# A change to a kernel

A Trainium2 kernel in Tile for eight cores. Each change is traced through the code before it is run; then its result is given, and at the end why.

## The inputs

From the reference program:

~~~python
kernel_name = 'mk_flamingo_gated_d2_seqx_r8_d5ba0e'
~~~

The reference program's inputs, by name, type and shape, before any split over the cores:

~~~text
x: bfloat16 [32, 64, 512]
ctx_4096: bfloat16 [32, 64, 512]
g_xattn: bfloat16 [2]
g_ffn: bfloat16 [2]
L0_xattn_Wq: bfloat16 [64, 64]
L0_xattn_bq: bfloat16 [64]
L0_xattn_Wk: bfloat16 [64, 64]
L0_xattn_bk: bfloat16 [64]
L0_xattn_Wv: bfloat16 [64, 64]
L0_xattn_bv: bfloat16 [64]
L0_xattn_Wo: bfloat16 [64, 64]
L0_xattn_bo: bfloat16 [64]
L0_ffn_route_w: bfloat16 [8, 512]
L0_ffn_A: bfloat16 [8, 16, 512]
L0_ffn_Bw: bfloat16 [8, 512, 16]
L1_xattn_Wq: bfloat16 [1536, 512]
L1_xattn_Wk: bfloat16 [384, 512]
L1_xattn_Wv: bfloat16 [384, 512]
L1_xattn_Wo: bfloat16 [512, 1536]
L1_ffn_router_w: bfloat16 [512, 16]
L1_ffn_router_b: bfloat16 [16]
L1_ffn_router_bias: bfloat16 [16]
L1_ffn_ew1: bfloat16 [16, 512, 128]
L1_ffn_eb1: bfloat16 [16, 128]
L1_ffn_ew2: bfloat16 [16, 512, 128]
L1_ffn_eb2: bfloat16 [16, 128]
L1_ffn_ew3: bfloat16 [16, 128, 512]
L1_ffn_eb3: bfloat16 [16, 512]
L1_ffn_sw1: bfloat16 [512, 256]
L1_ffn_sb1: bfloat16 [256]
L1_ffn_sw2: bfloat16 [512, 256]
L1_ffn_sb2: bfloat16 [256]
L1_ffn_sw3: bfloat16 [256, 512]
L1_ffn_sb3: bfloat16 [512]
~~~

## The kernel

This version passes the check below.

~~~python
import concourse.bass as bass
import concourse.tile as tile
from concourse import mybir
F = mybir.dt.float32
B = mybir.dt.bfloat16
A = mybir.AluOpType
ACT = mybir.ActivationFunctionType
X = mybir.AxisListType.X
BIG = -1.0e30
NS = 8
def input_shard_spec():
    r = ("core_a", "core_b", "hbm")
    return {"x": (r, None, None), "ctx_4096": (r, None, None)}
def windows(t, p0, p1, start, nblk, blk, width):
    v = t[p0:p1, start:start + width]
    ap = v.ap
    return bass.AP(v.tensor, v.offset, [ap[0], (blk, nblk), (1, width)])
def kernel(tc, ins, outs):
    nc = tc.nc
    V, S, G, T, SP = nc.vector, nc.scalar, nc.gpsimd, nc.tensor, nc.sync
    out = outs[0]
    from contextlib import ExitStack
    with ExitStack() as es:
        cp = es.enter_context(tc.sbuf_pool(name="const", bufs=1))
        wk = es.enter_context(tc.sbuf_pool(name="work", bufs=2))
        ps = es.enter_context(tc.psum_pool(name="ps", bufs=1))
        cur = [0]
        def bank():
            return ps.tile([128, 512], F, name="bank", tag=f"a{cur[0]}", bufs=4)
        def tbank():
            return ps.tile([128, 8, 128], B, name="tbank", tag=f"a{cur[0]}", bufs=4)
        share = {"qT": "kbd", "oT": "qbd", "pexp": "vm", "vT": "kpm", "pT": "kpm", "gb": "md", "x2": "xg", "rd": "ee0", "x3": "ee0", "x3T": "xT0", "vS": "ee1", "on": "ee2"}
        def wt(shape, dt, name, bufs=1):
            return wk.tile(shape, dt, name=name, tag=f"{share.get(name, name)}_{cur[0]}", bufs=bufs)
        with tc.block(schedule_with_timeline_sim=True):
            xb = cp.tile([128, 2, 512], B, name="xb")
            cb = cp.tile([128, 2, 512], B, name="cb")
            x_v = ins["x"].rearrange("(g b) c d -> (b c) g d", b=2)
            c_v = ins["ctx_4096"].rearrange("(g b) c d -> (b c) g d", b=2)
            w0 = cp.tile([64, 4, 64], B, name="w0")
            b0 = cp.tile([4, 64], B, name="b0")
            gts = cp.tile([128, 4], B, name="gts")
            SP.dma_start(out=xb[:], in_=x_v)
            S.dma_start(out=cb[:], in_=c_v)
            SP.dma_start(out=w0[:, 1, :], in_=ins["L0_xattn_Wk"][:, :])
            S.dma_start(out=w0[:, 0, :], in_=ins["L0_xattn_Wq"][:, :])
            SP.dma_start(out=b0[1:2, :], in_=ins["L0_xattn_bk"][:].unsqueeze(0))
            S.dma_start(out=b0[0:1, :], in_=ins["L0_xattn_bq"][:].unsqueeze(0))
            SP.dma_start(out=b0[2:3, :], in_=ins["L0_xattn_bv"][:].unsqueeze(0))
            S.preload_act_table_set("natural_log_exp_and_others")
            SP.dma_start(out=w0[:, 2, :], in_=ins["L0_xattn_Wv"][:, :])
            SP.dma_start(out=w0[:, 3, :], in_=ins["L0_xattn_Wo"][:, :])
            SP.dma_start(out=b0[3:4, :], in_=ins["L0_xattn_bo"][:].unsqueeze(0))
            SP.dma_start(out=gts[:, 0:2], in_=ins["g_xattn"][:].partition_broadcast(128))
            SP.dma_start(out=gts[:, 2:4], in_=ins["g_ffn"][:].partition_broadcast(128))
            rw0 = cp.tile([8, 512], B, name="rw0")
            SP.dma_start(out=rw0[:], in_=ins["L0_ffn_route_w"][:, :])
            bwn = cp.tile([128, 4, 8, 16], B, name="bwn")
            bwl = cp.tile([128, 8, 64], B, name="bwl")
            SP.dma_start(out=bwl[:], in_=ins["L0_ffn_Bw"].rearrange("e (p k) r -> p e (k r)", k=4))
            at = cp.tile([128, 4, 128], B, name="at")
            SP.dma_start_transpose(out=at[:], in_=ins["L0_ffn_A"].rearrange("e r d -> (e r) d"))
            ctxT = cp.tile([128, 4, 256], B, name="ctxT")
            SP.dma_start_transpose(out=ctxT[:], in_=ins["ctx_4096"].rearrange("b c d -> (b c) d"))
            rbias = cp.tile([128, 16], B, name="rbias")
            SP.dma_start(out=rbias[:], in_=ins["L1_ffn_router_bias"][:].partition_broadcast(128))
            rbc = cp.tile([16, 1], B, name="rbc")
            SP.dma_start(out=rbc[:], in_=ins["L1_ffn_router_bias"][:].unsqueeze(1))
            wkT = cp.tile([128, 4, 384], B, name="wkT")
            SP.dma_start_transpose(out=wkT[:], in_=ins["L1_xattn_Wk"][:, :])
            wvT = cp.tile([128, 4, 384], B, name="wvT")
            SP.dma_start_transpose(out=wvT[:], in_=ins["L1_xattn_Wv"][:, :])
            wqT = cp.tile([128, 4, 1536], B, name="wqT", tag="wqT")
            SP.dma_start_transpose(out=wqT[:], in_=ins["L1_xattn_Wq"][:, :])
            woT = cp.tile([128, 12, 512], B, name="woT", tag="woT")
            SP.dma_start_transpose(out=woT[:], in_=ins["L1_xattn_Wo"][:, :])
            rw1 = cp.tile([128, 4, 16], B, name="rw1")
            SP.dma_start(out=rw1[:], in_=ins["L1_ffn_router_w"].rearrange("(p k) e -> p k e", k=4))
            rb = cp.tile([128, 16], B, name="rb")
            SP.dma_start(out=rb[:], in_=ins["L1_ffn_router_b"][:].partition_broadcast(128))
            ebn = cp.tile([18, 2, 128], B, name="ebn")
            for i in (0, 1):
                SP.dma_start(out=ebn[0:16, i, :], in_=ins[f"L1_ffn_eb{i+1}"][:, :])
                SP.dma_start(out=ebn[16:18, i, :], in_=ins[f"L1_ffn_sb{i+1}"][:].rearrange("(a b) -> a b", b=128))
            eb3 = cp.tile([17, 512], B, name="eb3")
            SP.dma_start(out=eb3[0:16, :], in_=ins["L1_ffn_eb3"][:, :])
            SP.dma_start(out=eb3[16:17, :], in_=ins["L1_ffn_sb3"][:].unsqueeze(0))
            sw = [cp.tile([128, 4, 256], B, name=f"sw{i}") for i in (1, 2)]
            for i in (0, 1):
                SP.dma_start(out=sw[i][:], in_=ins[f"L1_ffn_sw{i+1}"].rearrange("(p k) i -> p k i", k=4))
            sw3 = cp.tile([128, 2, 512], B, name="sw3")
            SP.dma_start(out=sw3[:], in_=ins["L1_ffn_sw3"].rearrange("(c p) d -> p c d", p=128))
            ew12 = [cp.tile([128, NS, 4, 128], B, name=f"ew{i+1}") for i in (0, 1)]
            ew3 = cp.tile([128, NS, 512], B, name="ew3")
            def load_expert(e, t1, t2, t3):
                for i, t in ((0, t1), (1, t2)):
                    SP.dma_start(out=t, in_=ins[f"L1_ffn_ew{i+1}"][bass.ds(e, 1)].rearrange("e (p k) i -> p (e k) i", k=4))
                SP.dma_start(out=t3, in_=ins["L1_ffn_ew3"][bass.ds(e, 1)].rearrange("e i d -> i (e d)"))
            ident = cp.tile([128, 128], B, name="ident")
            G.memset(ident[:], 1.0)
            G.affine_select(out=ident[:], in_=ident[:], pattern=[[-1, 128]], compare_op=A.is_equal, fill=0.0, base=0, channel_multiplier=1)
            m32 = cp.tile([32, 47], B, name="m32")
            G.memset(m32[:], 0.0)
            G.affine_select(out=m32[:], in_=m32[:], pattern=[[1, 47]], compare_op=A.is_ge, fill=BIG, base=0, channel_multiplier=-1)
            G.affine_select(out=m32[:], in_=m32[:], pattern=[[-1, 47]], compare_op=A.is_ge, fill=BIG, base=15, channel_multiplier=1)
            zer = cp.tile([128, 128], B, name="zer")
            G.memset(zer[:], 0.0)
            hblk = cp.tile([128, 4, 32], B, name="hblk")
            dblk = cp.tile([128, 4, 8], B, name="dblk")
            G.memset(hblk[:], 0.0)
            G.memset(dblk[:], 0.0)
            mask = cp.tile([128, 47], B, name="mask")
            negi = cp.tile([128, 32], B, name="negi")
            for j in range(4):
                r = slice(32 * j, 32 * j + 32)
                G.memset(hblk[r, j, :], 1.0)
                G.memset(dblk[r, j, :], 1.0)
            hmask = cp.tile([128, 4], F, name="hmask")
            gmask = cp.tile([128, 4], F, name="gmask")
            epsT = cp.tile([128, 1], F, name="epsT")
            def consts():
                V.memset(epsT[:], 1e-5)
                V.tensor_reduce(out=hmask[:], in_=ident[:].rearrange("p (q h d) -> p h q d", q=4, d=8), op=A.add, axis=mybir.AxisListType.XY)
                V.tensor_reduce(out=gmask[:], in_=ident[:].rearrange("p (g r) -> p g r", g=4), op=A.add, axis=X)
                for j in range(4):
                    r = slice(32 * j, 32 * j + 32)
                    V.tensor_copy(out=mask[r, :], in_=m32[:])
                    V.tensor_scalar(out=negi[r, :], in0=ident[r, r], scalar1=-1.0, scalar2=None, op0=A.mult)
            tg = cp.tile([128, 4], F, name="tg")
            w0T = cp.tile([128, 4, 128], B, name="w0T")
            G.memset(w0T[:], 0.0)
            bia = cp.tile([128, 4], F, name="bia")
            bkm = cp.tile([128, 4], F, name="bkm")
            def w0_prep():
                pw, pw2 = bank(), bank()
                for i in (1, 0):
                    for h in range(2):
                        T.matmul(pw[64 * h:64 * h + 64, 64 * i:64 * i + 64], lhsT=w0[:, i, :], rhs=ident[0:64, 0:64], start=True, stop=True, tile_position=(0, 64 * h))
                for h in range(2):
                    r = slice(64 * h, 64 * h + 64)
                    V.tensor_copy(out=w0T[r, 0:2, r], in_=pw[r, 0:128].rearrange("p (a b) -> p a b", a=2))
                for h in range(2):
                    T.matmul(pw2[64 * h:64 * h + 64, 256:260], lhsT=b0[:], rhs=ident[0:4, 0:4], start=True, stop=True, tile_position=(0, 64 * h))
                for i in (2, 3):
                    for h in range(2):
                        T.matmul(pw2[64 * h:64 * h + 64, 64 * i:64 * i + 64], lhsT=w0[:, i, :], rhs=ident[0:64, 0:64], start=True, stop=True, tile_position=(0, 64 * h))
                V.tensor_copy(out=bia[:], in_=pw2[:, 256:260])
                V.tensor_scalar(out=bkm[:], in0=gmask[:], scalar1=bia[:, 1:2], scalar2=None, op0=A.mult)
                for h in range(2):
                    r = slice(64 * h, 64 * h + 64)
                    V.tensor_copy(out=w0T[r, 2:4, r], in_=pw2[r, 128:256].rearrange("p (a b) -> p a b", a=2))
            ebT = cp.tile([128, 2, 18], F, name="ebT")
            hid = cp.tile([128, 4, 4, 128], B, name="hid")
            kT = cp.tile([96, 4, 4, 128], B, name="kT")
            SC = 8.0 ** -0.5
            RS = 96.0 ** -0.5
            mrep = mask[:].unsqueeze(1)
            mine = [cp.tile([128, 512], B, name=f"mine{P}") for P in range(2)]
            tbo = cp.tile([128, 1], F, name="tbo")
            rT = cp.tile([128, 4, 8], B, name="rT")
            bwT = cp.tile([128, 4, 128], B, name="bwT")
            def gate_prep():
                eg = cp.tile([128, 4], F, name="eg")
                V.tensor_scalar(out=eg[:], in0=gts[:], scalar1=20.0, scalar2=-20.0, op0=A.min, op1=A.max)
                S.activation(out=eg[:], in_=eg[:], func=ACT.Exp, scale=2.0)
                V.tensor_scalar(out=eg[:], in0=eg[:], scalar1=1.0, scalar2=None, op0=A.add)
                V.reciprocal(out=eg[:], in_=eg[:])
                V.tensor_scalar(out=tg[:], in0=eg[:], scalar1=-2.0, scalar2=1.0, op0=A.mult, op1=A.add)
                V.tensor_tensor(out=tbo[:], in0=bia[:, 3:4], in1=tg[:, 0:1], op=A.mult)
            def ffn_prep():
                pr = tbank()
                V.tensor_copy(out=bwn[:], in_=bwl[:].rearrange("p e (k r) -> p k e r", k=4))
                for k in range(4):
                    T.transpose(pr[:, 4 + (k // 2), 64 * (k % 2):64 * (k % 2) + 8], rw0[:, 128 * k:128 * k + 128], ident[0:8, 0:8])
                    T.transpose(pr[:, k, :], bwn[:, k, :, :].rearrange("p e r -> p (e r)"), ident[:])
                V.tensor_copy(out=bwT[:].rearrange("p a b -> p (a b)").rearrange("p (o k) -> p k o", k=4), in_=pr[:, 0:4, :])
                for k in range(4):
                    V.tensor_copy(out=rT[:, k, :], in_=pr[:, 4 + (k // 2), 64 * (k % 2):64 * (k % 2) + 8])
            def layernorm(src):
                st = wt([128, 6], F, "st", 2)
                mv = wt([128, 2], F, "mv", 2)
                rs = wt([128, 1], F, "rs", 2)
                xn = wt([128, 512], B, "xn")
                V.bn_stats(out=st[:], in_=src)
                V.bn_aggr(out=mv[:], in_=st[:])
                S.activation(out=rs[:], in_=mv[:, 1:2], func=ACT.Ln, bias=epsT[:])
                S.activation(out=rs[:], in_=rs[:], func=ACT.Exp, scale=-0.5)
                V.tensor_scalar(out=xn[:], in0=src, scalar1=mv[:, 0:1], scalar2=rs[:], op0=A.subtract, op1=A.mult)
                return xn
            def layernorm_v(src):
                st = wt([128, 6], F, "st", 2)
                mv = wt([128, 2], F, "mv", 2)
                hv = wt([128, 1], F, "hv")
                y = wt([128, 2], F, "ny")
                xn = wt([128, 512], B, "xn")
                I = mybir.dt.int32
                V.bn_stats(out=st[:], in_=src)
                V.bn_aggr(out=mv[:], in_=st[:])
                V.tensor_scalar(out=hv[:], in0=mv[:, 1:2], scalar1=1e-5, scalar2=None, op0=A.add)
                V.tensor_scalar(out=y[:, 0:1].bitcast(I), in0=hv[:].bitcast(I), scalar1=1, scalar2=None, op0=A.logical_shift_right)
                V.tensor_scalar(out=y[:, 0:1].bitcast(I), in0=y[:, 0:1].bitcast(I), scalar1=-1, scalar2=0x5F3759DF, op0=A.mult, op1=A.add)
                V.tensor_scalar(out=hv[:], in0=hv[:], scalar1=-0.5, scalar2=None, op0=A.mult)
                for _ in range(4):
                    V.tensor_scalar(out=y[:, 1:2], in0=y[:, 0:1], scalar1=y[:, 0:1], scalar2=hv[:], op0=A.mult, op1=A.mult)
                    V.scalar_tensor_tensor(out=y[:, 0:1], in0=y[:, 1:2], scalar=1.5, in1=y[:, 0:1], op0=A.add, op1=A.mult)
                V.tensor_scalar(out=xn[:], in0=src, scalar1=mv[:, 0:1], scalar2=y[:, 0:1], op0=A.subtract, op1=A.mult)
                return xn
            def l0_attn(P):
                xn0 = xn0s[P]
                x1 = wt([128, 512], F, "x1")
                kp = wt([128, 576], B, "kp")
                vp = wt([128, 576], B, "vp")
                qp = wt([128, 560], B, "qp")
                md = wt([128, 4, 560], B, "md")
                kpm = wt([128, 4, 576], B, "kpm")
                qpm = wt([128, 4, 560], B, "qpm")
                for t in (kp, vp):
                    G.memset(t[:, 0:8], 0.0)
                    G.memset(t[:, 520:576], 0.0)
                G.memset(qp[:, 0:15], 0.0)
                G.memset(qp[:, 527:560], 0.0)
                G.memset(kpm[:, :, 0:8], 0.0)
                G.memset(kpm[:, :, 520:576], 0.0)
                G.memset(md[:, :, 0:15], 0.0)
                G.memset(md[:, :, 527:560], 0.0)
                pk, pv, pq = bank(), bank(), bank()
                T.matmul(pk[:], lhsT=w0T[:, 1, :], rhs=cb[:, P, :], start=True, stop=True)
                for g in range(4):
                    S.activation(out=kpm[:, g, 8:520], in_=pk[:], func=ACT.Identity, bias=bkm[:, g:g + 1], scale=gmask[:, g:g + 1])
                    if g == 1:
                        S.activation(out=kp[:, 8:520], in_=pk[:], func=ACT.Identity, bias=bia[:, 1:2])
                T.matmul(pq[:], lhsT=w0T[:, 0, :], rhs=xn0[:], start=True, stop=True)
                V.tensor_scalar(out=qp[:, 15:527], in0=pq[:], scalar1=bia[:, 0:1], scalar2=SC, op0=A.add, op1=A.mult)
                T.matmul(pv[:], lhsT=w0T[:, 2, :], rhs=cb[:, P, :], start=True, stop=True)
                kbd = wt([128, 18, 4, 32], B, "kbd")
                vm = wt([128, 18, 4, 32], B, "vm")
                qbd = wt([128, 16, 4, 32], B, "qbd")
                for h in range(4):
                    V.tensor_scalar(out=qbd[:, :, h, :], in0=qp[:, 15:527].rearrange("p (a b) -> p a b", b=32), scalar1=hmask[:, h:h + 1], scalar2=None, op0=A.mult)
                S.activation(out=vp[:, 8:520], in_=pv[:], func=ACT.Identity, bias=bia[:, 2:3])
                mx = wt([128, 4, 16], B, "mx")
                def s_stage(g):
                    for u in range(2):
                        sp = bank()
                        T.matmul(sp[:, 0:376], lhsT=ident[:], rhs=mrep.to_broadcast([128, 8, 47]), start=True, stop=False, skip_group_check=True)
                        for i in range(8):
                            ii = 8 * u + i
                            T.matmul(sp[:, 47 * i:47 * i + 47], lhsT=qbd[:, ii, :, :].rearrange("p a b -> p (a b)"),
                                     rhs=kpm[:, g, 32 * ii:32 * ii + 47], start=False, stop=(i == 7), skip_group_check=True)
                        us = slice(8 * u, 8 * u + 8)
                        V.tensor_reduce(out=mx[:, g, us], in_=sp[:, 0:376].rearrange("p (i s) -> p i s", s=47), op=A.max, axis=X)
                        G.tensor_tensor(out=md[:, g, 15 + 256 * u:271 + 256 * u].rearrange("p (a b) -> p a b", b=32), in0=mx[:, g, us].unsqueeze(2).to_broadcast([128, 8, 32]),
                                        in1=negi[:].unsqueeze(1).to_broadcast([128, 8, 32]), op=A.mult)
                def expand_k():
                    for h in range(4):
                        V.tensor_scalar(out=kbd[:, :, h, :], in0=kp[:].rearrange("p (a b) -> p a b", b=32), scalar1=hmask[:, h:h + 1], scalar2=None, op0=A.mult)
                def expand_q(g):
                    V.tensor_scalar(out=qpm[:, g, :], in0=qp[:], scalar1=gmask[:, g:g + 1], scalar2=None, op0=A.mult)
                def expand_v():
                    for h in range(4):
                        V.tensor_scalar(out=vm[:, :, h, :], in0=vp[:].rearrange("p (a b) -> p a b", b=32), scalar1=hmask[:, h:h + 1], scalar2=None, op0=A.mult)
                def t_stage(g):
                    ee = wt([128, 17, 47], B, f"ee{g}")
                    for j0, n in ((0, 8), (8, 9)):
                        st = bank()
                        T.matmul(st[:, 0:47 * n], lhsT=ident[:], rhs=mrep.to_broadcast([128, n, 47]), start=True, stop=False, skip_group_check=True)
                        for i in range(n):
                            j = j0 + i
                            T.matmul(st[:, 47 * i:47 * i + 47], lhsT=kbd[:, j, :, :].rearrange("p a b -> p (a b)"),
                                     rhs=qpm[:, g, 32 * j:32 * j + 47], start=False, stop=False, skip_group_check=True)
                        T.matmul(st[:, 0:47 * n], lhsT=hblk[:].rearrange("p a b -> p (a b)"), rhs=windows(md[:, g, :], 0, 128, 32 * j0, n, 32, 47), start=False, stop=True, skip_group_check=True)
                        S.activation(out=ee[:, j0:j0 + n, :].rearrange("p a b -> p (a b)"), in_=st[:, 0:47 * n], func=ACT.Exp)
                    return ee
                def v_stage(g, ee):
                    r = slice(32 * g, 32 * g + 32)
                    for j in range(17):
                        lo, hi = max(0, 32 * j - 15), min(512, 32 * j + 32)
                        o = 32 * j - 15
                        T.matmul(num[r, lo:hi], lhsT=vT[:, j, r], rhs=ee[:, j, lo - o:hi - o], start=False, stop=(j == 16), skip_group_check=True, tile_position=(0, 32 * g))
                    db = dblk[:].rearrange("p a b -> p (a b)")
                    T.matmul(den[r, :], lhsT=db, rhs=ee[:, 0:16, 15:47], start=True, stop=False, skip_group_check=True, tile_position=(0, 32 * g))
                    T.matmul(den[r, :].rearrange("p (a b) -> p a b", b=32)[:, :, 17:32], lhsT=db, rhs=ee[:, 1:17, 0:15], start=False, stop=True, skip_group_check=True, tile_position=(0, 32 * g))
                yield
                s_stage(0)
                yield
                expand_k()
                expand_q(0)
                s_stage(1)
                yield
                es_ = [t_stage(0)]
                yield
                expand_q(1)
                s_stage(2)
                yield
                es_.append(t_stage(1))
                yield
                expand_q(2)
                s_stage(3)
                yield
                es_.append(t_stage(2))
                yield
                expand_q(3)
                expand_v()
                vT = wt([128, 17, 128], B, "vT")
                for j0, n in ((0, 8), (8, 8), (16, 1)):
                    pt = tbank()
                    for j in range(n):
                        T.transpose(pt[:, j, :], vm[:, j0 + j, :, :].rearrange("p a b -> p (a b)"), ident[:])
                    S.copy(out=vT[:, j0:j0 + n, :], in_=pt[:, 0:n, :])
                yield
                es_.append(t_stage(3))
                xg = wt([128, 512], F, "xg")
                G.tensor_scalar(out=xg[:], in0=xb[:, P, :], scalar1=tbo[:], scalar2=None, op0=A.add)
                yield
                num, den = bank(), bank()
                T.matmul(num[:], lhsT=zer[:], rhs=cb[:, 0, :], start=True, stop=False, skip_group_check=True)
                for g in range(4):
                    v_stage(g, es_[g])
                    yield
                rd = wt([128, 512], F, "rd")
                S.activation(out=rd[:], in_=den[:], func=ACT.Ln)
                S.activation(out=rd[:], in_=rd[:], func=ACT.Exp, scale=-1.0)
                on = wt([128, 512], B, "on")
                V.tensor_tensor(out=on[:], in0=num[:], in1=rd[:], op=A.mult)
                po = bank()
                T.matmul(po[:], lhsT=w0T[:, 3, :], rhs=on[:], start=True, stop=True)
                V.scalar_tensor_tensor(out=x1[:], in0=po[:], scalar=tg[:, 0:1], in1=xg[:], op0=A.mult, op1=A.add)
                return x1
            def l0_ffn(P, x1):
                x2 = wt([128, 512], F, "x2")
                xn1 = layernorm(x1[:])
                pt = tbank()
                for k in range(4):
                    T.transpose(pt[:, k, :], xn1[:, 128 * k:128 * k + 128], ident[:])
                yield
                xT = wt([128, 4, 128], B, "xT0")
                V.tensor_copy(out=xT[:], in_=pt[:, 0:4, :])
                ph = bank()
                for k in range(4):
                    T.matmul(ph[:, 128:136], lhsT=xT[:, k, :], rhs=rT[:, k, :], start=(k == 0), stop=(k == 3))
                ph2 = bank()
                for k in range(4):
                    T.matmul(ph2[:, 0:128], lhsT=xT[:, k, :], rhs=at[:, k, :], start=(k == 0), stop=(k == 3))
                lg = wt([128, 8], F, "lg")
                V.tensor_copy(out=lg[:], in_=ph[:, 128:136])
                m1 = wt([128, 1], F, "m1")
                V.tensor_reduce(out=m1[:], in_=lg[:], op=A.max, axis=X)
                rw = wt([128, 8], F, "rw")
                V.scalar_tensor_tensor(out=rw[:], in0=lg[:], scalar=m1[:], in1=lg[:], op0=A.is_equal, op1=A.mult)
                wh = wt([128, 8, 16], B, "wh")
                V.tensor_tensor(out=wh[:], in0=ph2[:, 0:128].rearrange("p (e r) -> p e r", r=16), in1=rw[:].unsqueeze(2).to_broadcast([128, 8, 16]), op=A.mult)
                yield
                pt2 = tbank()
                T.transpose(pt2[:, 0, :], wh[:].rearrange("p a b -> p (a b)"), ident[:])
                whT = wt([128, 128], B, "whT")
                V.tensor_copy(out=whT[:], in_=pt2[:, 0, :])
                py = bank()
                T.matmul(py[:], lhsT=whT[:], rhs=bwT[:].rearrange("p a b -> p (a b)"), start=True, stop=True)
                V.scalar_tensor_tensor(out=x2[:], in0=py[:], scalar=tg[:, 2:3], in1=x1[:], op0=A.mult, op1=A.add)
                return x2
            def ctx_prep():
                V.tensor_copy(out=hid[:, :, :, 0:64], in_=ctxT[:].rearrange("p k (b s) -> p k b s", b=4))
                for v2 in range(2):
                    pk = bank()
                    for vv in range(2):
                        kv = 2 * v2 + vv
                        for k in range(4):
                            T.matmul(pk[0:96, 256 * vv:256 * vv + 256], lhsT=wkT[:, k, 96 * kv:96 * kv + 96], rhs=ctxT[:, k, :], start=(k == 0), stop=(k == 3))
                    S.copy(out=kT[:, 2 * v2:2 * v2 + 2, :, 0:64], in_=pk[0:96, :].rearrange("p (v b s) -> p v b s", v=2, b=4))
            def l1_attn(P, x2):
                x3 = wt([128, 512], F, "x3")
                xn2 = layernorm(x2[:])
                b0_ = 2 * P
                pt = tbank()
                for k in range(4):
                    T.transpose(pt[:, k, :], xn2[:, 128 * k:128 * k + 128], ident[:])
                V.tensor_copy(out=hid[:, :, b0_:b0_ + 2, 64:128], in_=pt[:, 0:4, :].rearrange("p k (b s) -> p k b s", b=2))
                yield
                lat = hid[:, :, b0_:b0_ + 2, 64:128]
                qT = wt([96, 2, 16, 64], B, "qT")
                vS = wt([128, 2, 384], B, "vS")
                pk = bank()
                for kv in range(4):
                    for k in range(4):
                        T.matmul(pk[0:96, 128 * kv:128 * kv + 128], lhsT=wkT[:, k, 96 * kv:96 * kv + 96], rhs=lat[:, k], start=(k == 0), stop=(k == 3))
                S.copy(out=kT[:, :, b0_:b0_ + 2, 64:128], in_=pk[0:96, :].rearrange("p (v b s) -> p v b s", v=4, b=2))
                for h4 in range(4):
                    pq = bank()
                    for hh in range(4):
                        h = 4 * h4 + hh
                        for k in range(4):
                            T.matmul(pq[0:96, 128 * hh:128 * hh + 128], lhsT=wqT[:, k, 96 * h:96 * h + 96], rhs=lat[:, k], start=(k == 0), stop=(k == 3))
                    (S.copy if h4 % 2 else V.tensor_copy)(out=qT[:, :, 4 * h4:4 * h4 + 4, :].rearrange("p b h q -> p h b q"), in_=pq[0:96, :].rearrange("p (h b q) -> p h b q", h=4, b=2))
                    yield
                for b in range(2):
                    pv = bank()
                    for k in range(4):
                        T.matmul(pv[:, 0:384], lhsT=hid[:, k, b0_ + b, :], rhs=wvT[:, k, :], start=(k == 0), stop=(k == 3))
                    (S.copy if b % 2 else V.tensor_copy)(out=vS[:, b, :], in_=pv[:, 0:384])
                oT = wt([128, 12, 128], B, "oT")
                pexps = wt([128, 2, 8, 128], B, "pexp")
                pTs = wt([128, 2, 8, 128], B, "pT")
                for b in range(2):
                    pexp, pT = pexps[:, b], pTs[:, b]
                    sm = wt([128, 8], F, "sm", 2)
                    nm = wt([128, 8], F, "nm", 2)
                    ri = wt([128, 8], F, "ri", 2)
                    yield
                    for u in range(2):
                        sc = bank()
                        for i in range(4):
                            ii = 4 * u + i
                            kv, hf = ii // 2, ii % 2
                            T.matmul(sc[:, 128 * i:128 * i + 128], lhsT=qT[:, b, 4 * kv + 2 * hf:4 * kv + 2 * hf + 2, :].rearrange("p h q -> p (h q)"),
                                     rhs=kT[:, kv, b0_ + b, :], start=True, stop=True)
                        us = slice(4 * u, 4 * u + 4)
                        V.tensor_reduce(out=nm[:, us], in_=sc[:].rearrange("p (i s) -> p i s", s=128), op=A.max, axis=X)
                        V.tensor_scalar(out=nm[:, us], in0=nm[:, us], scalar1=-RS, scalar2=None, op0=A.mult)
                        for i in range(4):
                            S.activation(out=pexp[:, 4 * u + i, :], in_=sc[:, 128 * i:128 * i + 128], func=ACT.Exp, scale=RS, bias=nm[:, 4 * u + i:4 * u + i + 1], accum_out=sm[:, 4 * u + i:4 * u + i + 1])
                        V.reciprocal(out=ri[:, us], in_=sm[:, us])
                        V.tensor_tensor(out=pexp[:, us, :], in0=pexp[:, us, :], in1=ri[:, us].unsqueeze(2).to_broadcast([128, 4, 128]), op=A.mult)
                    yield
                    pt = tbank()
                    for i in range(8):
                        T.transpose(pt[:, i, :], pexp[:, i, :], ident[:])
                    V.tensor_copy(out=pT, in_=pt[:])
                    segs = ((0, 0, 96, 0), (0, 96, 32, 1), (1, 0, 64, 1), (1, 64, 64, 2), (2, 0, 32, 2), (2, 32, 32, 3), (2, 64, 64, 3))
                    yield
                    for k2 in range(2):
                        po = bank()
                        for kv in (2 * k2, 2 * k2 + 1):
                            pr4 = pT[:, 2 * kv:2 * kv + 2, :].rearrange("p a (g q) -> p (a g) q", g=2)
                            used = [0, 0, 0, 0]
                            for c, p0, n, g in segs:
                                col = 96 * kv + used[g]
                                used[g] += n
                                cc = 3 * (kv - 2 * k2) + c
                                T.matmul(po[p0:p0 + n, 64 * cc:64 * cc + 64], lhsT=vS[:, b, col:col + n], rhs=pr4[:, g, :], start=True, stop=True, tile_position=(0, p0), skip_group_check=True)
                        (S.copy if k2 else V.tensor_copy)(out=oT[:, 6 * k2:6 * k2 + 6, 64 * b:64 * b + 64], in_=po[:, 0:384].rearrange("p (c q) -> p c q", q=64))
                yield
                py = bank()
                for c in range(12):
                    T.matmul(py[:], lhsT=oT[:, c, :], rhs=woT[:, c, :], start=(c == 0), stop=(c == 11))
                V.scalar_tensor_tensor(out=x3[:], in0=py[:], scalar=tg[:, 1:2], in1=x2[:], op0=A.mult, op1=A.add)
                return x3
            perm = cp.tile([18, 18], B, name="perm")
            idx = cp.tile([1, 17], mybir.dt.int32, name="idx")
            def rank_prep():
                tri = cp.tile([16, 16], F, name="tri")
                io = cp.tile([16, 16], F, name="io")
                ic = cp.tile([16, 1], B, name="ic")
                G.memset(tri[:], 1.0)
                G.affine_select(out=tri[:], in_=tri[:], pattern=[[-1, 16]], compare_op=A.is_gt, fill=0.0, base=0, channel_multiplier=1)
                G.iota(io[:], pattern=[[1, 16]], base=0, channel_multiplier=0, allow_small_or_imprecise_dtypes=True)
                G.iota(ic[:], pattern=[[0, 1]], base=0, channel_multiplier=1, allow_small_or_imprecise_dtypes=True)
                rbf = cp.tile([16, 1], F, name="rbf")
                c1 = cp.tile([16, 16], F, name="c1")
                c2 = cp.tile([16, 16], F, name="c2")
                rk = cp.tile([16, 1], F, name="rk")
                V.tensor_copy(out=rbf[:], in_=rbc[:])
                V.tensor_scalar(out=c1[:], in0=rbias[0:16, :], scalar1=rbf[:], scalar2=None, op0=A.is_gt)
                V.scalar_tensor_tensor(out=c2[:], in0=rbias[0:16, :], scalar=rbf[:], in1=tri[:], op0=A.is_equal, op1=A.mult)
                V.tensor_tensor(out=c1[:], in0=c1[:], in1=c2[:], op=A.add)
                V.tensor_reduce(out=rk[:], in_=c1[:], op=A.add, axis=X)
                V.tensor_copy(out=perm[:], in_=ident[0:18, 0:18])
                V.tensor_scalar(out=perm[0:16, 0:16], in0=io[:], scalar1=rk[:], scalar2=None, op0=A.is_equal)
                bf = cp.tile([1, 16], F, name="bf")
                m8 = cp.tile([1, 8], F, name="m8b")
                V.tensor_copy(out=bf[:], in_=rbias[0:1, :])
                V.max(out=m8[:], in_=bf[:])
                V.tensor_scalar(out=m8[:, 1:2], in0=m8[:, 1:2], scalar1=-1.01, scalar2=None, op0=A.add)
                V.tensor_scalar(out=bf[:], in0=bf[:], scalar1=m8[:, 1:2], scalar2=None, op0=A.is_ge)
                cn = cp.tile([1, 1], F, name="cn")
                V.tensor_reduce(out=cn[:], in_=bf[:], op=A.add, axis=X)
                V.tensor_copy(out=idx[:, 16:17], in_=cn[:])
                pi = bank()
                T.matmul(pi[0:1, 0:16], lhsT=ic[:], rhs=perm[0:16, 0:16], start=True, stop=True)
                V.tensor_copy(out=idx[:, 0:16], in_=pi[0:1, 0:16])
                for s in range(NS):
                    e = nc.values_load(idx[0:1, s:s + 1], engines={mybir.EngineType.SP}, min_val=0, max_val=15)
                    load_expert(e, ew12[0][:, s], ew12[1][:, s], ew3[:, s, :])
            def moe_prep():
                pb = bank()
                for i in (0, 1):
                    T.matmul(pb[:, 18 * i:18 * i + 18], lhsT=ebn[:, i, :], rhs=perm[:], start=True, stop=True)
                V.tensor_copy(out=ebT[:], in_=pb[:, 0:36].rearrange("p (a b) -> p a b", a=2))
            def gate_rows(out, lo, n, gT):
                for r in range(n):
                    T.matmul(out[:, 128 * r:128 * r + 128], lhsT=perm[0:16, lo + r:lo + r + 1].to_broadcast([16, 128]), rhs=gT[0:16, :], start=True, stop=True)
            def expert(ph, s1, hh, w1, w2, ei, x3T):
                for a, w in ((0, w1), (1, w2)):
                    for k in range(4):
                        T.matmul(ph[:, 128 * a:128 * a + 128], lhsT=w(k), rhs=x3T[:, k, :], start=(k == 0), stop=(k == 3))
                S.activation(out=s1, in_=ph[:, 0:128], func=ACT.Silu, bias=ebT[:, 0, ei:ei + 1])
                V.scalar_tensor_tensor(out=hh, in0=ph[:, 128:256], scalar=ebT[:, 1, ei:ei + 1], in1=s1, op0=A.add, op1=A.mult)
            engs = (mybir.EngineType.PE, mybir.EngineType.DVE, mybir.EngineType.Activation)
            many = []
            def more_experts(P, x3, x3T, gT):
                if not many:
                    many.append(nc.values_load(idx[0:1, 16:17], engines=set(engs) | {mybir.EngineType.SP}, min_val=0, max_val=16))
                with tc.If(many[0] > NS):
                    acc2 = bank()
                    for s in range(NS, 16):
                        t1 = wt([128, 4, 128], B, "f1")
                        t2 = wt([128, 4, 128], B, "f2")
                        t3 = wt([128, 512], B, "f3")
                        e = nc.values_load(idx[0:1, s:s + 1], engines={mybir.EngineType.SP}, min_val=0, max_val=15)
                        load_expert(e, t1[:], t2[:], t3[:])
                        ph, pg = bank(), bank()
                        gate_rows(pg, s, 1, gT)
                        f4 = wt([128, 128], B, "f4")
                        f5 = wt([128, 128], B, "f5")
                        expert(ph, f4[:], f5[:], lambda k: t1[:, k, :], lambda k: t2[:, k, :], s, x3T)
                        V.tensor_tensor(out=f5[:], in0=f5[:], in1=pg[:, 0:128], op=A.mult)
                        T.matmul(acc2[:], lhsT=f5[:], rhs=t3[:], start=(s == NS), stop=(s == 15))
                    V.scalar_tensor_tensor(out=x3[:], in0=acc2[:], scalar=tg[:, 3:4], in1=x3[:], op0=A.mult, op1=A.add)
            def moe(P, x3):
                xn3 = layernorm_v(x3[:])
                x3T = wt([128, 4, 128], B, "x3T")
                pt = tbank()
                for k in range(4):
                    T.transpose(pt[:, k, :], xn3[:].rearrange("p (d k) -> p k d", k=4)[:, k, :], ident[:])
                V.tensor_copy(out=x3T[:], in_=pt[:, 0:4, :])
                yield
                gT = wt([17, 128], B, "gT")
                V.memset(gT[:], 1.0)
                pl = bank()
                for k in range(4):
                    T.matmul(pl[:, 0:16], lhsT=x3T[:, k, :], rhs=rw1[:, k, :], start=(k == 0), stop=(k == 3))
                lg = wt([128, 16], F, "lg1")
                V.tensor_tensor(out=lg[:], in0=pl[:, 0:16], in1=rb[:], op=A.add)
                nm = wt([128, 1], F, "nm1")
                V.tensor_reduce(out=nm[:], in_=lg[:], op=A.max, axis=X)
                V.tensor_scalar(out=nm[:], in0=nm[:], scalar1=-0.5, scalar2=None, op0=A.mult)
                ssum = wt([128, 1], F, "ssum")
                pr1 = wt([128, 16], F, "pr1")
                S.activation(out=lg[:], in_=lg[:], func=ACT.Tanh, scale=0.5, bias=nm[:])
                V.tensor_scalar(out=pr1[:], in0=lg[:], scalar1=-1.0, scalar2=1.0, op0=A.mult, op1=A.add)
                V.reciprocal(out=pr1[:], in_=pr1[:])
                V.scalar_tensor_tensor(out=pr1[:], in0=lg[:], scalar=1.0, in1=pr1[:], op0=A.add, op1=A.mult)
                V.tensor_reduce(out=ssum[:], in_=pr1[:], op=A.add, axis=X)
                V.reciprocal(out=ssum[:], in_=ssum[:])
                scr = wt([128, 16], F, "scr")
                V.scalar_tensor_tensor(out=scr[:], in0=pr1[:], scalar=ssum[:], in1=rbias[:], op0=A.mult, op1=A.add)
                m8 = wt([128, 8], F, "m8")
                V.max(out=m8[:], in_=scr[:])
                gt = wt([128, 16], B, "gt")
                V.scalar_tensor_tensor(out=gt[:], in0=scr[:], scalar=m8[:, 1:2], in1=scr[:], op0=A.is_ge, op1=A.mult)
                yield
                pg = tbank()
                T.transpose(pg[0:16, 0, :], gt[:], ident[:])
                V.tensor_copy(out=gT[0:16, :], in_=pg[0:16, 0, :])
                gb = wt([128, NS, 128], B, "gb")
                for q in range(NS // 4):
                    pgb = bank()
                    gate_rows(pgb, 4 * q, 4, gT)
                    (S.copy if q % 2 else V.tensor_copy)(out=gb[:, 4 * q:4 * q + 4, :], in_=pgb[:].rearrange("p (a b) -> p a b", a=4))
                yield
                more_experts(P, x3, x3T, gT)
                acc = bank()
                T.matmul(acc[:], lhsT=gT[:], rhs=eb3[:], start=True, stop=False)
                for e2 in range(1 + NS // 2):
                    ph = bank()
                    hh = wt([128, 2, 128], B, "hh", 2)
                    s1 = wt([128, 2, 128], B, "s1", 2)
                    for z in range(2):
                        s = 2 * e2 + z - 2
                        if s < 0:
                            w = [lambda k, a=a: sw[a][:, k, 128 * z:128 * z + 128] for a in range(2)]
                        else:
                            w = [lambda k, a=a: ew12[a][:, s, k, :] for a in range(2)]
                        expert(ph[:, 256 * z:256 * z + 256], s1[:, z, :], hh[:, z, :], w[0], w[1], s if s >= 0 else 18 + s, x3T)
                    if e2 > 0:
                        V.tensor_tensor(out=hh[:], in0=hh[:], in1=gb[:, 2 * e2 - 2:2 * e2, :], op=A.mult)
                    yield
                    for z in range(2):
                        s = 2 * e2 + z - 2
                        w3 = sw3[:, s + 2, :] if s < 0 else ew3[:, s, :]
                        T.matmul(acc[:], lhsT=hh[:, z, :], rhs=w3, start=False, stop=(s == NS - 1))
                V.scalar_tensor_tensor(out=mine[P][:], in0=acc[:], scalar=tg[:, 3:4], in1=x3[:], op0=A.mult, op1=A.add)
            def late():
                stack = ExitStack()
                seen = set()
                for i in reversed(nc.cur_bb.bb.instructions):
                    if i.engine in engs and i.engine not in seen:
                        seen.add(i.engine)
                        stack.enter_context(tc.issue_after(i))
                return stack
            def stream(P):
                x1 = yield from l0_attn(P)
                yield
                x2 = yield from l0_ffn(P, x1)
                yield
                x3 = yield from l1_attn(P, x2)
                yield
                yield from moe(P, x3)
            with tc.manual_schedule(engines={mybir.EngineType.DVE}):
                consts()
                xn0s = []
                for P in range(2):
                    cur[0] = P
                    xn0s.append(layernorm(xb[:, P, :]))
                cur[0] = 0
                w0_prep()
            gens = [stream(0), stream(1)]
            step = [0, 0]
            alive = [True, True]
            events = {4: gate_prep, 9: ffn_prep, 11: rank_prep, 17: ctx_prep, 24: moe_prep}
            LAG = 7
            def advance(P):
                if not alive[P]:
                    return
                cur[0] = P
                try:
                    next(gens[P])
                except StopIteration:
                    alive[P] = False
                step[P] += 1
                f = events.get(step[P]) if P == 0 else None
                if f:
                    with late():
                        f()
            while any(alive):
                advance(0)
                if step[0] > LAG or not alive[0]:
                    advance(1)
        every = [cp.tile([128, 8, 512], B, name=f"every{P}", tag=("wqT", "woT")[P]) for P in range(2)]
        ov = out.rearrange("(r h b) c d -> h (b c) r d", h=2, b=2)
        with tc.collective(replica_groups=[list(range(8))], shared_outs=[e[:] for e in every], sems=2) as cc:
            for P in range(2):
                cc.remote_dma_broadcast_einops(every[P][:], mine[P][:], remote_sem=cc.sems[P], repeat="R p f -> S p R f")
            for P in range(2):
                cc.wait_inc(cc.sems[P], 16, acquire=[every[P][:]])
        for P in range(2):
            (SP if P == 0 else S).dma_start(out=ov[P], in_=every[P][:])
~~~

## The check

Each version is built for the chip and then run in the instruction-level simulator with its race detector on. The run must end, and the outputs must be finite and agree with the reference within bounds. A version can fail by a data race, a semaphore race, a deadlock, NaN or inf, wrong values, a read of memory that it has not written, or a refusal by the build. The simulator fills memory that was never written with NaN and refuses most reads of bytes that still belong to an earlier tile. Tile gives a tile its slot at its first write; tiles of one tag take their slots in the order in which the code first writes them, while other ready work may be reordered; a deadlock over slots is found when the kernel is built.

## Change 1, to the kernel above

~~~diff
--- before.py
+++ after.py
@@ -176,6 +176,10 @@
                 V.tensor_copy(out=bwT[:].rearrange("p a b -> p (a b)").rearrange("p (o k) -> p k o", k=4), in_=pr[:, 0:4, :])
                 for k in range(4):
                     V.tensor_copy(out=rT[:, k, :], in_=pr[:, 4 + (k // 2), 64 * (k % 2):64 * (k % 2) + 8])
+            def warm(rhs, n):
+                b = bank()
+                for _ in range(n):
+                    T.matmul(b[:, 0:rhs.free_size()], lhsT=ident[:], rhs=rhs, start=True, stop=True)
             def layernorm(src):
                 st = wt([128, 6], F, "st", 2)
                 mv = wt([128, 2], F, "mv", 2)
@@ -200,8 +204,9 @@
                 V.tensor_scalar(out=y[:, 0:1].bitcast(I), in0=hv[:].bitcast(I), scalar1=1, scalar2=None, op0=A.logical_shift_right)
                 V.tensor_scalar(out=y[:, 0:1].bitcast(I), in0=y[:, 0:1].bitcast(I), scalar1=-1, scalar2=0x5F3759DF, op0=A.mult, op1=A.add)
                 V.tensor_scalar(out=hv[:], in0=hv[:], scalar1=-0.5, scalar2=None, op0=A.mult)
-                for _ in range(4):
-                    V.tensor_scalar(out=y[:, 1:2], in0=y[:, 0:1], scalar1=y[:, 0:1], scalar2=hv[:], op0=A.mult, op1=A.mult)
+                for _ in range(3):
+                    V.tensor_tensor(out=y[:, 1:2], in0=y[:, 0:1], in1=y[:, 0:1], op=A.mult)
+                    V.tensor_tensor(out=y[:, 1:2], in0=y[:, 1:2], in1=hv[:], op=A.mult)
                     V.scalar_tensor_tensor(out=y[:, 0:1], in0=y[:, 1:2], scalar=1.5, in1=y[:, 0:1], op0=A.add, op1=A.mult)
                 V.tensor_scalar(out=xn[:], in0=src, scalar1=mv[:, 0:1], scalar2=y[:, 0:1], op0=A.subtract, op1=A.mult)
                 return xn
@@ -500,14 +505,13 @@
                 if not many:
                     many.append(nc.values_load(idx[0:1, 16:17], engines=set(engs) | {mybir.EngineType.SP}, min_val=0, max_val=16))
                 with tc.If(many[0] > NS):
-                    acc2 = bank()
+                    acc2, ph, pg = bank(), bank(), bank()
                     for s in range(NS, 16):
                         t1 = wt([128, 4, 128], B, "f1")
                         t2 = wt([128, 4, 128], B, "f2")
                         t3 = wt([128, 512], B, "f3")
                         e = nc.values_load(idx[0:1, s:s + 1], engines={mybir.EngineType.SP}, min_val=0, max_val=15)
                         load_expert(e, t1[:], t2[:], t3[:])
-                        ph, pg = bank(), bank()
                         gate_rows(pg, s, 1, gT)
                         f4 = wt([128, 128], B, "f4")
                         f5 = wt([128, 128], B, "f5")
@@ -516,7 +520,7 @@
                         T.matmul(acc2[:], lhsT=f5[:], rhs=t3[:], start=(s == NS), stop=(s == 15))
                     V.scalar_tensor_tensor(out=x3[:], in0=acc2[:], scalar=tg[:, 3:4], in1=x3[:], op0=A.mult, op1=A.add)
             def moe(P, x3):
-                xn3 = layernorm_v(x3[:])
+                xn3 = (layernorm_v if P else layernorm)(x3[:])
                 x3T = wt([128, 4, 128], B, "x3T")
                 pt = tbank()
                 for k in range(4):
@@ -532,13 +536,17 @@
                 V.tensor_tensor(out=lg[:], in0=pl[:, 0:16], in1=rb[:], op=A.add)
                 nm = wt([128, 1], F, "nm1")
                 V.tensor_reduce(out=nm[:], in_=lg[:], op=A.max, axis=X)
-                V.tensor_scalar(out=nm[:], in0=nm[:], scalar1=-0.5, scalar2=None, op0=A.mult)
                 ssum = wt([128, 1], F, "ssum")
                 pr1 = wt([128, 16], F, "pr1")
-                S.activation(out=lg[:], in_=lg[:], func=ACT.Tanh, scale=0.5, bias=nm[:])
-                V.tensor_scalar(out=pr1[:], in0=lg[:], scalar1=-1.0, scalar2=1.0, op0=A.mult, op1=A.add)
-                V.reciprocal(out=pr1[:], in_=pr1[:])
-                V.scalar_tensor_tensor(out=pr1[:], in0=lg[:], scalar=1.0, in1=pr1[:], op0=A.add, op1=A.mult)
+                if P == 0:
+                    V.tensor_scalar(out=nm[:], in0=nm[:], scalar1=-1.0, scalar2=None, op0=A.mult)
+                    S.activation(out=pr1[:], in_=lg[:], func=ACT.Exp, bias=nm[:])
+                else:
+                    V.tensor_scalar(out=nm[:], in0=nm[:], scalar1=-0.5, scalar2=None, op0=A.mult)
+                    S.activation(out=lg[:], in_=lg[:], func=ACT.Tanh, scale=0.5, bias=nm[:])
+                    V.tensor_scalar(out=pr1[:], in0=lg[:], scalar1=-1.0, scalar2=1.0, op0=A.mult, op1=A.add)
+                    V.reciprocal(out=pr1[:], in_=pr1[:])
+                    V.scalar_tensor_tensor(out=pr1[:], in0=lg[:], scalar=1.0, in1=pr1[:], op0=A.add, op1=A.mult)
                 V.tensor_reduce(out=ssum[:], in_=pr1[:], op=A.add, axis=X)
                 V.reciprocal(out=ssum[:], in_=ssum[:])
                 scr = wt([128, 16], F, "scr")
@@ -557,13 +565,11 @@
                     gate_rows(pgb, 4 * q, 4, gT)
                     (S.copy if q % 2 else V.tensor_copy)(out=gb[:, 4 * q:4 * q + 4, :], in_=pgb[:].rearrange("p (a b) -> p a b", a=4))
                 yield
-                more_experts(P, x3, x3T, gT)
                 acc = bank()
-                T.matmul(acc[:], lhsT=gT[:], rhs=eb3[:], start=True, stop=False)
                 for e2 in range(1 + NS // 2):
                     ph = bank()
-                    hh = wt([128, 2, 128], B, "hh", 2)
-                    s1 = wt([128, 2, 128], B, "s1", 2)
+                    hh = wt([128, 2, 128], B, "hh", 3)
+                    s1 = wt([128, 2, 128], B, "s1", 3)
                     for z in range(2):
                         s = 2 * e2 + z - 2
                         if s < 0:
@@ -577,7 +583,9 @@
                     for z in range(2):
                         s = 2 * e2 + z - 2
                         w3 = sw3[:, s + 2, :] if s < 0 else ew3[:, s, :]
-                        T.matmul(acc[:], lhsT=hh[:, z, :], rhs=w3, start=False, stop=(s == NS - 1))
+                        T.matmul(acc[:], lhsT=hh[:, z, :], rhs=w3, start=(s == -2), stop=False)
+                T.matmul(acc[:], lhsT=gT[:], rhs=eb3[:], start=False, stop=True)
+                more_experts(P, x3, x3T, gT)
                 V.scalar_tensor_tensor(out=mine[P][:], in0=acc[:], scalar=tg[:, 3:4], in1=x3[:], op0=A.mult, op1=A.add)
             def late():
                 stack = ExitStack()
@@ -607,7 +615,7 @@
             step = [0, 0]
             alive = [True, True]
             events = {4: gate_prep, 9: ffn_prep, 11: rank_prep, 17: ctx_prep, 24: moe_prep}
-            LAG = 7
+            LAG = 4
             def advance(P):
                 if not alive[P]:
                     return
~~~

### Trace

1. Hunks in order.
 - (a) `warm(rhs, n)` is defined; it would take one `a{cur}` bank and write it with `ident`.
 - (b) `layernorm_v`: three Newton trips instead of four; the two-scalar multiply becomes two `V.tensor_tensor` on `y` and `hv`.
 - (c) `more_experts`: `acc2, ph, pg` are named once before the loop, tag `a{P}`, 4 bufs.
 - (d) `moe`: `layernorm` for P=0, `layernorm_v` for P=1.
 - (e) Softmax numerators: Exp for P=0, Tanh form for P=1; touches `lg`, `nm`, `pr1`.
 - (f) `more_experts` and the `eb3` matmul leave the front of the expert loop; `hh` and `s1` go from 2 to 3 bufs.
 - (g) The expert matmuls take `start=(s == -2), stop=False`; the `eb3` matmul closes `acc`, then `more_experts` runs.
 - (h) `LAG` 7 to 4.

2. Hunk (a). Is `warm` called? No printed line calls it, so neither `bank()` nor `rhs.free_size()` in its body executes. No instruction is added.

3. Hunk (b). Operands: `y` is [128, 2] F, `hv` [128, 1] F, all in SBUF and starting at partition 0. The Trainium skill's VectorE page on two Vector instructions with no wait between them warns of two SBUF inputs in different quadrants; here both start in quadrant 0.
 Trip 1: `y1 = y0*y0`, `y1 = y1*hv` with hv = -0.5·v, `y0 = (y1 + 1.5)*y0`. That is the rsqrt step. Each read of a just-written element is a tile dependency that Tile orders.
 Is three trips enough? The magic seed is off by about 3.4%. The error follows 1.5e²: about 1.8e-3, then 5e-6, then below fp32 rounding. The integer step done in fp32 loses low bits only, a relative change near 1e-5 of the seed. The result then goes to a bf16 `xn`. Values hold.

4. Hunk (d). `layernorm` asks for `st`, `mv`, `rs` (2 bufs) and `xn` (1 buf). In stream 0 the last earlier `xn` readers are the `T.transpose` lines of `l1_attn`, which end long before `xn3`. `epsT` is written in `consts()`. The Ln with `bias=epsT[:]`, then Exp with scale -0.5, give (var+1e-5)^-0.5, the same function as `layernorm_v`. Tags `hv_0` and `ny_0` simply disappear.

5. Hunk (e). For P=0: `nm = -max`, `pr1 = exp(lg - max)`, all 16 columns written before `V.tensor_reduce(out=ssum[:], in_=pr1[:])`. For P=1, t = tanh((lg-max)/2) and (1+t)/(1-t) = exp(lg-max). At the maximum both give 1. Could the two forms disagree enough to flip the top-2 test? ScalarE's measured exp error on the chip is at most 165 ULP, near 2e-5 relative; only a near tie could flip, and nothing printed makes one.
 The bias `nm` is a [128, 1] F pointer, a legal operand. ACT now runs Ln and Exp in stream 0 next to Silu in stream 1 or Silu later in its own stream. That costs table switches; the skill's ScalarE page says a compiler pass puts a load before each activation that needs one, so values are unaffected.

6. Hunks (f) and (g), accumulation into `acc`. The loop has five trips, e2 = 0..4.
 - e2=0: z=0 gives s=-2, `start=True`; z=1 gives s=-1, start False. Weights are `sw3[:, 0]` and `sw3[:, 1]`.
 - e2=2: s=2,3, `ew3[:, 2]`, `ew3[:, 3]`, gates `gb[:, 2:4]`; start False.
 - e2=4: s=6,7, gates `gb[:, 6:8]`; stop False.
 - Then `gT` × `eb3`, start False, stop True.
 Exactly one start, and it is the first write in the bank. PSUM's written bits for all 512 columns and 128 partitions are set by it, so the rest add. Does any other start land in that bank between? `ph` is a different live tile of the tag, hence another bank; stream 1 uses tag `a1`. `gT` rows 0..15 come from the transpose copy and row 16 from `V.memset(gT[:], 1.0)`, both earlier. The sum has the same terms as before.

7. Slots of tag `a0` in that loop. First-write order is now `pgb`, `pgb`, `ph(0)`, `acc`, `ph(1)`, and so on, since the first `acc` write needs `hh(0)`. Can later `ph` tiles fill all four slots before `acc`? `ph(1)` is first written after `acc` in code, so `acc` gets its slot first. Each `ph` is freed by the Silu and the `scalar_tensor_tensor`, neither of which reads `acc`.
 For `hh` with 3 bufs: `hh(3)` waits for `hh(0)`, freed by the e2=0 `acc` matmuls, and `acc` already holds a slot. No cycle.

8. Hunk (c) with the new call place: is there room inside the If? `acc` is written before it and read after it by the `mine[P]` line, so it stays live. Inside: `pg` first, then `ph`, then `acc2`. Total 4 of 4 slots. All loop `ph` tiles have had their last reads in code before the If, and `pgb` too. A fifth bank is never asked for, precisely because `ph, pg` are no longer renamed per trip.
 Trips s=9, 12, 15: `gate_rows(pg, s, 1, gT)` rewrites `pg` columns 0..127 after the DVE multiply of the trip before; `ph` is rewritten after ACT and DVE read it. These are write-after-read pairs on one tile, which Tile orders by bank. `acc2` starts at s=8 and stops at 15. `f1`..`f5` keep one buffer, each freed by its own trip's matmul.

9. Are the If's inputs still alive at its new place? `x3T` (tag `xT0_P`), `gT`, `x3` (tag `ee0_P`) are not followed by another tile of their tags in that stream. `x3` is updated by `acc2*tg3`, then `mine = acc*tg3 + x3`: both branches give the same value as before. `many[0]` is loaded in stream 0, before stream 1's use. `idx` is from `rank_prep` at step 11.

10. What crosses stream 0's If? The yields of `l0_attn` count 14, one follows, `l0_ffn` gives 2, one follows, `l1_attn` gives 12 (1 + 4 + 6 + 1), one follows, and `moe` 8. The If is traced in call 40, with stream 1 at call 35, after its `ph(0)`. Its `hh(0)` is live on tag `hh_1`, separate from stream 0's tags, and its first `acc` write comes after the If. No `a1` bank is needed inside.

11. Hunk (h). Stream 1 now starts when `step[0]` is 5. Reads against producers:
 - `tg`, `tbo`: `gate_prep` at 4, before stream 1's first call; `tbo` is read near stream 1's call 10.
 - `rT`, `bwT`: `ffn_prep` at 9; stream 1's call 17 falls at stream 0's 21.
 - `hid` and `kT` columns 0:64: `ctx_prep` at 17; stream 1 reads them from about its call 24.
 - `ebT`: `moe_prep` at 24; stream 1's call 35 is at 39.
 Every producer is traced first. Could `late()` close a cycle where stream 1's instructions are the last on an engine? Its edges run from event instructions to already traced ones. Those stream 1 instructions wait only on earlier data and tag `_1` slots; the events take `_0` slots. Stream 0's own slot sequence, with `num`, `den` and the `rank_prep` bank (3 of 4), does not depend on `LAG`.

12. Space. Growth is 512 B for each of `hh`, `s1` in both streams, 2 KiB, less the small `hv_0`, `ny_0`. A rough total: const near 89 KB, each work set near 51 KB, together about 192 KB against about 208 KiB. It fits with over 5 KiB spare.

13. Weighing. No fault was met. The riskiest new access is the If run while `acc` is held: `acc2, ph, pg = bank(), bank(), bank()` makes four of four banks, and its being outside the loop closes that. Second is the moved start, closed by `start=(s == -2)`. The forecast is that the run ends with matching values.

Verdict before the run: it passes the check (chance of passing: 87 in 100).

### Result

The version passed the check.

## Why change 1 passed

A near version deadlocked:

~~~text
concourse.bass_interp.DeadlockException: Deadlock detected!
Tile bank_2120 (needed by I-2101, BassTileConditionalBlock from kernel.py::507) is waiting for a slot of tag 'a0' of pool 'ps' (bufs=4); only 1 of that tag's slots is held (by bank_1849), but this control-flow block can't start until as many are free as its body uses.
If the tiles on a line above must be live at the same time, raise bufs= for their tag or give some of them another tag.
Core 0, ins I-2368, InstTensorScalarPtr from kernel.py::590 deadlocked waiting for instruction I-2367, InstTensorScalarPtr from kernel.py::522 to complete in instruction I-2368
[cut]
~~~

From that version to this one:

~~~diff
--- before.py
+++ after.py
@@ -506,5 +506,5 @@
                     many.append(nc.values_load(idx[0:1, 16:17], engines=set(engs) | {mybir.EngineType.SP}, min_val=0, max_val=16))
                 with tc.If(many[0] > NS):
-                    acc2 = bank()
+                    acc2, ph, pg = bank(), bank(), bank()
                     for s in range(NS, 16):
                         t1 = wt([128, 4, 128], B, "f1")
@@ -513,5 +513,4 @@
                         e = nc.values_load(idx[0:1, s:s + 1], engines={mybir.EngineType.SP}, min_val=0, max_val=15)
                         load_expert(e, t1[:], t2[:], t3[:])
-                        ph, pg = bank(), bank()
                         gate_rows(pg, s, 1, gT)
                         f4 = wt([128, 128], B, "f4")
~~~

The place most likely to break is the control-flow block in `more_experts`, which now stands after the last write of `acc` and before the line that reads it into `mine[P]`. `acc` therefore holds one of the four slots of tag `a0` or `a1` across the block. The line `acc2, ph, pg = bank(), bank(), bank()` limits the body to three banks for all eight trips, and 1 + 3 = 4.

The near version keeps `ph, pg = bank(), bank()` inside `for s in range(NS, 16)`, so the body names 1 + 2 × 8 = 17 tiles. The message gives the rule: the block "can't start until as many are free as its body uses". It reports one slot held, by `bank_1849`, likely `acc`. With three slots free and the block still waiting, the body must have been charged all four. The multiply-add into `mine[P]`, likely I-2368, waits for likely the `x3` update, I-2367, inside the block. That read is what would free `acc`, so the wait is circular.

The starting kernel had the same per-trip line but called `more_experts` before `acc` was first written, so no accumulator was held. The moved start flag also holds: `start=(s == -2)` is the first write of `acc`, and the `eb3` matmul closes the group.

On a chip. No chip run of this version is shown, and a pass in the simulator leaves that open.

The trace in hindsight. The forecast was right. Step 8 decided it: it counts `acc` plus three banks and names the hoisted line. It says "A fifth bank is never asked for" without stating the block-entry rule, which comes from the message, so its account of the near fault is partial.

Step 5 is wrong in the first half of "next to Silu in stream 1 or Silu later in its own stream": the Ln and Exp are traced in stream 0's calls 32 and 33, when stream 1 has made 27 and 28 calls, and its first Silu is in call 35. The second half holds.

Step 8 is false in "each freed by its own trip's matmul" for `f4`: its last reader is the `V.scalar_tensor_tensor` in `expert`, on DVE. `f1`, `f2`, `f3` and `f5` are last read by matmuls.

The pass settles step 7's slot order, step 11's doubt about `late()` with `LAG = 4`, and that the tiles fit, which step 12 only estimated.

To carry over. When a conditional block is moved to where a PSUM tile stays live across it, add that held slot to every slot the body uses and compare with `bufs`. Tiles renamed on each trip inside the body can raise its charge above what one trip needs.
